# A change to a kernel

A Trainium2 kernel in Tile for eight cores. Each change is traced through the code before it is run; then its result is given, and at the end why.

## The inputs

From the reference program:

~~~python
kernel_name = 'mk_macaron_d1_jaxref_r8_4bf8b1'
~~~

The reference program's inputs, by name, type and shape, before any split over the cores:

~~~text
L0_attn_x: bfloat16 [4, 512, 256]
L0_attn_Wq: bfloat16 [256, 256]
L0_attn_bq: bfloat16 [256]
L0_attn_Wk: bfloat16 [256, 256]
L0_attn_bk: bfloat16 [256]
L0_attn_Wv: bfloat16 [256, 256]
L0_attn_bv: bfloat16 [256]
L0_attn_Wo: bfloat16 [256, 256]
L0_attn_bo: bfloat16 [256]
L0_ffn_Wg: bfloat16 [8, 256, 256]
L0_ffn_Wu: bfloat16 [8, 256, 256]
L0_ffn_Wd: bfloat16 [8, 256, 256]
L0_ffn_Wr: bfloat16 [256, 8]
L0_ffn_temperature: bfloat16 [1]
~~~

## The kernel

This version passes the check below.

~~~python
import numpy as np
import concourse.bass as bass
import concourse.tile as tile
from concourse import mybir
from concourse.libnrt import (
    TRN2_NUM_CORES_PER_NODE,
    PhysicalAddress,
    get_dma_mask_from_physical,
    logical_to_physical_core_id,
)
from concourse.masks import make_identity
BF = mybir.dt.bfloat16
F32 = mybir.dt.float32
ALU = mybir.AluOpType
ACT = mybir.ActivationFunctionType
AX = mybir.AxisListType
POOL = mybir.EngineType.Pool
P = 128
D = 256
E = 8
F = 256
H = 16
HD = 16
LN_EPS = 1e-5
G_CENTER = float(1.0 / np.e)
G_LOWER = float(0.5 - np.log(4.0 / 3.0))
G_UPPER = 0.5
CHIP = list(range(8))
LNEXP = "natural_log_exp_and_others"
SILU = "silu_and_others"
BIG = 1e30
SC = float(1.0 / np.sqrt(HD))
def input_shard_spec():
    return {
        "L0_attn_x": (("core_a", "core_b"), "hbm", None),
        "L0_attn_Wq": ("hbm", None),
        "L0_attn_Wk": ("hbm", None),
        "L0_attn_Wv": ("hbm", None),
        "L0_attn_bq": ("hbm",),
        "L0_attn_bk": ("hbm",),
        "L0_attn_bv": ("hbm",),
    }
def _route(arm, rank):
    lg = arm.logical - arm.logical % 8 + rank
    slot = arm.node_id_4
    dst = logical_to_physical_core_id(lg % TRN2_NUM_CORES_PER_NODE, slot & 1, trn_type="TRN2")
    pa = PhysicalAddress.from_phys(dst)
    mask = get_dma_mask_from_physical(arm.pa.phys, dst)
    return pa, mask
def _phys_tables_equal():
    n = TRN2_NUM_CORES_PER_NODE
    a = [logical_to_physical_core_id(i, 0, trn_type="TRN2") for i in range(n)]
    b = [logical_to_physical_core_id(i, 1, trn_type="TRN2") for i in range(n)]
    return a == b
def _n_engines(mask):
    return bin(mask).count("1")
def kernel(tc: tile.TileContext, ins: dict, outs: list) -> None:
    nc = tc.nc
    n_arms = TRN2_NUM_CORES_PER_NODE if _phys_tables_equal() else 4 * TRN2_NUM_CORES_PER_NODE
    with (
        tc.sbuf_pool(name="const", bufs=1) as cp,
        tc.sbuf_pool(name="work", bufs=2) as wp,
        tc.psum_pool(name="ps", bufs=4) as pp,
    ):
        xall = [cp.tile([P, 2, 2, P], BF, name=f"xall{b}") for b in range(2)]
        xc = [cp.tile([P, P], BF, name=f"xc{b}") for b in range(2)]
        gath = [cp.tile([P, 8, D], BF, name=f"gath{b}") for b in range(2)]
        shared = [t[:] for t in xall + xc + gath]
        with tc.collective(replica_groups=[CHIP], shared_outs=shared, sems=6) as cc:
            with tc.manual_schedule(engines={mybir.EngineType.PE}):
                Kernel(tc, ins, outs[0], n_arms, cp, wp, pp, xall, xc, gath, cc).run()
class Kernel:
    def __init__(self, tc, ins, out, n_arms, cp, wp, pp, xall, xc, gath, cc):
        self.tc, self.nc, self.ins, self.out, self.n_arms = tc, tc.nc, ins, out, n_arms
        self.cp, self.wp, self.pp = cp, wp, pp
        self.xall, self.xc, self.gath, self.cc = xall, xc, gath, cc
        self.n_routers = 0
    def s_slot(self, shape, dt=F32):
        return self.pp.tile(shape, dt, name="s", tag="s", bufs=4)
    def t_slot(self, shape, dt=F32):
        return self.pp.tile(shape, dt, name="t", tag="t", bufs=3)
    def c_slot(self, shape, dt=F32):
        return self.pp.tile(shape, dt, name="c", tag="c", bufs=1)
    def mm(self, o, l, r, start, stop=True):
        self.nc.tensor.matmul(o, l, r, start=start, stop=stop, skip_group_check=True)
    def warm(self, n):
        if n:
            w = self.t_slot([P, 512])
            for _ in range(n):
                self.mm(w[:], self.ones[:, 0:P], self.ones[:], True)
    def table(self, name, after=None):
        ld = self.nc.scalar.preload_act_table_set(name)
        if after is not None:
            self.tc.add_manual_dep(
                ld.ins,
                after.ins.name,
                mybir.DependencyInfo(mybir.DependencyClass.NoSync, mybir.DependencyReason.DATA),
                reason="table set order",
            )
    def setup(self):
        nc, cp, ins = self.nc, self.cp, self.ins
        xa = self.xa = cp.tile([P, 2, D], BF, name="xa")
        nc.sync.dma_start(out=xa[:], in_=ins["L0_attn_x"][0].rearrange("(n p) d -> p n d", p=P))
        wr = self.wr = cp.tile([P, 2, E], BF, name="wr")
        nc.scalar.dma_start(out=wr[:], in_=ins["L0_ffn_Wr"][:, :].rearrange("(c p) e -> p c e", p=P))
        temp = self.temp = cp.tile([P, 1], BF, name="temp")
        nc.scalar.dma_start(out=temp[:], in_=ins["L0_ffn_temperature"][:].unsqueeze(0).broadcast_to([P, 1]))
        ones = self.ones = cp.tile([P, 512], BF, name="ones")
        nc.vector.memset(ones[:], 1.0)
        eps = self.eps = cp.tile([P, 1], F32, name="eps")
        nc.vector.memset(eps[:], LN_EPS)
        self.table(LNEXP)
        dbias = self.dbias = cp.tile([P, 1], F32, name="dbias")
        nc.vector.memset(dbias[:], -G_CENTER)
        ident = self.ident = cp.tile([P, P], BF, name="ident")
        make_identity(nc, ident[:])
        self.fbvs = [cp.tile([P, nb, 14], F32, name=f"fbv{nb}{i}") for i, nb in enumerate((2, 2))]
        for t in self.fbvs:
            for i in range(6):
                nc.gpsimd.memset(t[:, :, 8 + i : 9 + i], -1.0 - i)
        wg = self.wg = cp.tile([P, E, 2, F], BF, name="wg")
        wu = self.wu = cp.tile([P, E, 2, F], BF, name="wu")
        wd = self.wd = cp.tile([P, E, 2, D], BF, name="wd")
        src = {
            "g": (wg, ins["L0_ffn_Wg"][:, :, :].rearrange("e (c p) f -> p e c f", p=P)),
            "u": (wu, ins["L0_ffn_Wu"][:, :, :].rearrange("e (c p) f -> p e c f", p=P)),
            "d": (wd, ins["L0_ffn_Wd"][:, :, :].rearrange("e (c p) f -> p e c f", p=P)),
        }
        def load(k, p):
            t, a = src[k]
            for e in (2 * p, 2 * p + 1):
                nc.sync.dma_start(out=t[:, e], in_=a[:, e])
        for p in range(2):
            load("g", p)
            load("u", p)
        self.bqk = cp.tile([P, 2, 8, 32], BF, name="bqk")
        nc.gpsimd.memset(self.bqk[:], 0.0)
        nc.gpsimd.memset(self.bqk[0:1, 1, :, HD : HD + 1], 1.0)
        self.bo = cp.tile([P, D], BF, name="bo")
        nc.gpsimd.memset(self.bo[:], 0.0)
        for i, k in enumerate("qk"):
            nc.gpsimd.dma_start(
                out=self.bqk[0:1, i, :, 0:HD], in_=ins[f"L0_attn_b{k}"][:].rearrange("(h d) -> h d", d=HD).unsqueeze(0)
            )
        self.boT = cp.tile([P, 2], BF, name="boT")
        nc.gpsimd.dma_start(out=self.boT[:], in_=ins["L0_attn_bo"][:].rearrange("(c p) -> p c", p=P))
        nc.gpsimd.dma_start(out=self.bo[0:1, :], in_=ins["L0_attn_bo"][:].unsqueeze(0))
        self.bvT = cp.tile([P, 1], BF, name="bvT")
        nc.gpsimd.dma_start(out=self.bvT[:], in_=ins["L0_attn_bv"][:].unsqueeze(1))
        self.wraw = {}
        for k in "qkv":
            w = cp.tile([P, D], BF, name=f"wraw_{k}")
            nc.sync.dma_start(out=w[:], in_=ins[f"L0_attn_W{k}"][:, :])
            self.wraw[k] = w
        load("g", 2)
        load("u", 2)
        w = self.wraw["o"] = cp.tile([P, 2, D], BF, name="wraw_o")
        nc.sync.dma_start(out=w[:], in_=ins["L0_attn_Wo"][:, :].rearrange("(c p) i -> p c i", p=P))
        load("g", 3)
        load("u", 3)
        for p in range(4):
            load("d", p)
    def setup_late(self):
        nc, cp = self.nc, self.cp
        par = self.par = nc.vector.snap(nc.vector.partition_id() % 2)
        self.own = {n: nc.vector.snap(par * n) for n in (E, P, D)}
        self.oth = {n: nc.vector.snap((1 - par) * n) for n in (E, P, D)}
        self.pid_sp = nc.sync.snap(nc.sync.partition_id())
        self.negq = cp.tile([P, 2, P], BF, name="negq")
        self.cap = cp.tile([P, 2, P], BF, name="cap")
        for t, sgn, keep, fill in ((self.negq, 1, 0.0, -BIG), (self.cap, -1, BIG, 0.0)):
            nc.gpsimd.memset(t[:], keep)
            nc.gpsimd.affine_select(
                out=t[:],
                in_=t[:],
                pattern=[[0, 2], [-sgn, P]],
                compare_op=ALU.is_ge,
                fill=fill,
                base=0,
                channel_multiplier=sgn,
            )
        self.va = cp.tile([P, 4, 8, HD + 1], BF, name="va")
        nc.gpsimd.memset(self.va[:, :, :, HD : HD + 1], 1.0)
        self.ex = [cp.tile([P, n, 4, 32], BF, name=f"ex{i}") for i, n in enumerate((1, 1, 2, 2, 2))]
        for t in self.ex:
            nc.gpsimd.memset(t[:], 0.0)
        self.wqk = cp.tile([P, 2, 2, 8, 32], BF, name="wqk")
        nc.gpsimd.memset(self.wqk[:], 0.0)
    def ln_stats(self, src, mv):
        st = self.wp.tile([P, 6], F32, name="st")
        self.nc.vector.bn_stats(st[:], src)
        return lambda: self.nc.vector.bn_aggr(mv, st[:])
    def ln_rstd(self, mv, rs):
        nc = self.nc
        lv = self.wp.tile([P, 1], F32, name="lv")
        nc.scalar.activation(lv[:], mv[:, 1:2], ACT.Ln, bias=self.eps[:], scale=1.0)
        self.last_exp = nc.scalar.activation(rs, lv[:], ACT.Exp, scale=-0.5)
    def ln_norm(self, src, mv, rs):
        xn = self.wp.tile([P, D], BF, name="xn")
        self.nc.vector.tensor_scalar(xn[:], src, mv[:, 0:1], rs, ALU.subtract, ALU.mult)
        return xn
    def ln_a(self, src, mv, rs):
        with self.tc.high_priority():
            self.ln_stats(src, mv)()
            self.ln_rstd(mv, rs)
            return self.ln_norm(src, mv, rs)
    def ln_b(self, xn, xnT):
        nc = self.nc
        pt = self.t_slot([P, 2 * P], BF)
        for c in range(2):
            nc.tensor.transpose(pt[:, c * P : (c + 1) * P], xn[:, c * P : (c + 1) * P], self.ident[:])
        nc.vector.tensor_copy(xnT, pt[:])
    def router(self, lgs, mv, rs):
        nc = self.nc
        nb = 2
        k = f"_{self.n_routers}"
        fbv = self.fbvs[self.n_routers]
        self.n_routers += 1
        def tile(shape, name, dt=F32):
            return self.cp.tile(shape, dt, name=name + k)
        t = tile([P, nb, E], "t_lg")
        rsi = tile([P, nb], "rsi")
        for b in range(nb):
            nc.vector.scalar_tensor_tensor(t[:, b, :], self.sneg[:], mv[:, b, 0:1], lgs[b], ALU.mult, ALU.add)
            yield
        for b in range(nb):
            nc.vector.tensor_scalar(rsi[:, b : b + 1], rs[:, b : b + 1], self.invt[:], None, ALU.mult)
            yield
        inh = tile([P, nb, E], "inh")
        for b in range(nb):
            nc.scalar.activation(inh[:, b, :], t[:, b, :], ACT.Exp, scale=rsi[:, b : b + 1])
        nc.vector.tensor_scalar(inh[:], inh[:], 1.0, None, ALU.add)
        nc.vector.reciprocal(inh[:], inh[:])
        yield
        dist = tile([P, nb, E], "dist")
        nc.scalar.activation(dist[:], inh[:], ACT.Abs, bias=self.dbias[:])
        ex = tile([P, nb, E], "ex")
        fb = fbv[:, :, 0:8]
        nc.scalar.activation(fb, dist[:], ACT.Exp, scale=-1.0 / 0.3)
        self.last_exp = nc.scalar.activation(ex[:], dist[:], ACT.Exp, scale=-1.0 / 0.1)
        zone = tile([P, nb, E], "zone")
        nc.vector.tensor_scalar(zone[:], inh[:], G_LOWER, None, ALU.is_ge)
        nc.vector.scalar_tensor_tensor(zone[:], inh[:], G_UPPER, zone[:], ALU.is_le, ALU.mult)
        yield
        rep = tile([P, nb, 8], "rep")
        hit = tile([P, nb, 14], "hit")
        for b in range(nb):
            nc.vector.max(rep[:, b, :], fb[:, b, :])
        wz = tile([P, nb, E], "wz")
        ws = tile([P, nb], "ws")
        nc.vector.tensor_tensor(wz[:], ex[:], zone[:], ALU.mult)
        nc.vector.tensor_copy(rep[:, :, 2:8], fbv[:, :, 8:14])
        nc.vector.tensor_reduce(ws[:], wz[:], AX.X, ALU.add)
        for b in range(nb):
            nc.vector.match_replace(hit[:, b, :], rep[:, b, :], fbv[:, b, :], -9.0)
        none = tile([P, nb], "none")
        nc.vector.tensor_scalar(none[:], ws[:], 1e-8, None, ALU.is_lt)
        sel = tile([P, nb, E], "sel")
        nc.vector.scalar_tensor_tensor(sel[:], hit[:, :, 0:8], -8.0, fb, ALU.is_lt, ALU.mult)
        for b in range(nb):
            nc.vector.scalar_tensor_tensor(
                wz[:, b, :], sel[:, b, :], none[:, b : b + 1], wz[:, b, :], ALU.mult, ALU.add
            )
        nc.vector.tensor_reduce(ws[:], wz[:], AX.X, ALU.add)
        nc.vector.tensor_scalar(ws[:], ws[:], 1e-8, 2.0, ALU.max, ALU.mult)
        nc.vector.reciprocal(ws[:], ws[:])
        wt = tile([P, nb, E], "wt", BF)
        nc.vector.tensor_tensor(wt[:], wz[:], ws[:].unsqueeze(2).broadcast_to([P, nb, E]), ALU.mult)
        yield wt
    def spread(self, wt, wb, b, i):
        nc = self.nc
        for g in range(2):
            pw = self.s_slot([P, 4, P])
            for e in range(4):
                nc.tensor.matmul(
                    pw[:, e, :],
                    wt[:, i, 4 * g + e : 4 * g + e + 1].broadcast_to([P, P]),
                    self.ident[:],
                    start=True,
                    stop=True,
                )
            nc.scalar.copy(wb[:, b, 4 * g : 4 * g + 4, :], pw[:])
    def gate_up(self, p, b, xnT):
        nc = self.nc
        g = self.s_slot([P, 2, 2, P])
        u = self.t_slot([P, 2, 2, P])
        for ps, w in ((g, self.wg), (u, self.wu)):
            for e in range(2):
                for fc in range(2):
                    for c in range(2):
                        self.mm(
                            ps[:, e, fc, :], w[:, 2 * p + e, c, fc * P : (fc + 1) * P], xnT[:, c, :], c == 0, c == 1
                        )
        sg = self.wp.tile([P, 2, 2, P], BF, name="sg", bufs=3)
        self.last_silu = nc.scalar.activation(sg[:], g[:], ACT.Silu)
        h = self.wp.tile([P, 2, 2, P], BF, name="h", bufs=8)
        nc.vector.tensor_tensor(h[:], u[:], sg[:], ALU.mult)
        self.hs[p, b] = h
    def weigh(self, p, b, wb, eng):
        hw = self.wp.tile([P, 2, 2, P], BF, name="hw", bufs=8)
        eng.tensor_tensor(
            hw[:],
            self.hs[p, b][:],
            wb[:, b, 2 * p : 2 * p + 2, :].unsqueeze(2).broadcast_to([P, 2, 2, P]),
            ALU.mult,
        )
        self.hs[p, b] = hw
    def down(self, p, b, y, first, last):
        hw = self.hs[p, b]
        for e in range(2):
            for fc in range(2):
                self.mm(
                    y[:],
                    hw[:, e, fc, :],
                    self.wd[:, 2 * p + e, fc, :],
                    first and e == 0 and fc == 0,
                    last and e == 1 and fc == 1,
                )
    def downs(self, b, order=(0, 1, 2, 3)):
        y = self.c_slot([P, D]) if b == 0 else self.s_slot([P, D])
        for p in order:
            self.down(p, b, y, p == order[0], p == order[3])
        return y
    def weighs(self, b, wb):
        for p in range(4):
            self.weigh(p, b, wb, self.nc.gpsimd if p == 2 else self.nc.vector)
    def attn_weights(self):
        nc, cp = self.nc, self.cp
        self.wv = cp.tile([P, 2, P], BF, name="wv")
        pb = self.s_slot([P, 4])
        for i in range(2):
            for ch in range(2):
                w = self.bqk[:, i, 4 * ch : 4 * ch + 4, :].rearrange("p h r -> p (h r)")
                self.mm(pb[:, 2 * i + ch : 2 * i + ch + 1], w, self.ones[:, 0:1], i == 0 and ch == 0)
        self.bT = cp.tile([P, 4], F32, name="bT")
        nc.vector.tensor_copy(self.bT[:], pb[:])
        self.bvf = cp.tile([P, 1], F32, name="bvf")
        nc.vector.tensor_copy(self.bvf[:], self.bvT[:])
        pt = self.s_slot([P, 3, 2, P], BF)
        for i, k in enumerate("qkv"):
            for c in range(2):
                nc.tensor.transpose(pt[:, i, c, :], self.wraw[k][:, c * P : (c + 1) * P], self.ident[:])
        for i in range(2):
            nc.scalar.copy(self.wqk[:, i, :, :, 0:HD], pt[:, i].rearrange("p c (h d) -> p c h d", d=HD))
        nc.scalar.copy(self.wv[:], pt[:, 2])
        self.wo = [cp.tile([P, D + E], BF, name=f"wo{i}") for i in range(2)]
        self.wol = [cp.tile([P, E], BF, name=f"wol{i}") for i in range(2)]
        pt = self.s_slot([P, 2, 2, P], BF)
        pw = self.s_slot([P, 2, E])
        for c in range(2):
            for oc in range(2):
                nc.tensor.transpose(pt[:, c, oc, :], self.wraw["o"][:, oc, c * P : (c + 1) * P], self.ident[:])
        for c in range(2):
            for oc in range(2):
                self.mm(pw[:, c, :], self.wraw["o"][:, oc, c * P : (c + 1) * P], self.wr[:, oc, :], c == 0 and oc == 0)
        ptf = pt[:].rearrange("p c o t -> p (c o t)")
        pwf = pw[:].rearrange("p c e -> p (c e)")
        for i, at in enumerate((self.own, self.oth)):
            nc.vector.tensor_copy(self.wo[i][:, 0:D], ptf[:, bass.ds(at[D], D)])
            nc.vector.tensor_copy(self.wo[i][:, D : D + E], pwf[:, bass.ds(at[E], E)])
            nc.vector.tensor_tensor(self.wol[i][:], pwf[:, bass.ds(at[E], E)], self.wo[i][:, D : D + E], ALU.subtract)
    def qkv(self, b):
        nc = self.nc
        x = self.xall[b]
        ps = [self.s_slot([P, 2, 2, P]) for _ in range(2)]
        for i in (1, 0):
            for ch in range(2):
                for c in range(2):
                    w = self.wqk[:, i, c, 4 * ch : 4 * ch + 4, :].rearrange("p h r -> p (h r)")
                    self.mm(ps[i][:, ch], w, x[:, :, c, :], c == 0, c == 1)
        for ch in range(2):
            nc.vector.tensor_scalar(self.kT[:, ch, b:4:2, :], ps[1][:, ch], self.bT[:, 2 + ch : 3 + ch], None, ALU.add)
            nc.scalar.activation(
                self.qT[:, ch, b:4:2, :], ps[0][:, ch], ACT.Identity, bias=self.bT[:, ch : ch + 1], scale=1.0
            )
        v = self.s_slot([P, 2, P])
        for n in range(2):
            for c in range(2):
                self.mm(v[:, n, :], x[:, n, c, :], self.wv[:, c, :], n == 0 and c == 0, c == 1)
        nc.scalar.copy(self.va[:, b:4:2, :, 0:HD], v[:].rearrange("p n (h d) -> p n h d", d=HD))
    GROUPS = (("x", 0), ("x", 1), ("y", 0), ("y", 1), ("z", None))
    def parts(self, g):
        kind, ch = self.GROUPS[g]
        if kind == "x":
            return [(ch, 3, 0, 4)]
        if kind == "y":
            return [(ch, 2, 0, 3), (ch, 0, 3, 1)]
        return [(0, 1, 0, 2), (1, 1, 2, 2)]
    def diagonal(self, g, tile):
        kind = self.GROUPS[g][0]
        return tile[:, 3:4, :] if kind == "x" else tile[:, 2:4, :] if kind == "y" else tile[:, 1:4:2, :]
    def scores(self, g, half):
        nc = self.nc
        tiles = []
        for j in (2 * half, 2 * half + 1):
            t = self.s_slot([P, 4, P])
            d = self.diagonal(g, t)
            self.mm(d, self.ident[:], self.negq[:, 0 : d.shape[1], :], True)
            tiles.append((j, t))
        todo = []
        for i in range(len(self.parts(g))):
            for j, t in tiles:
                ch, qb, col, nk = self.parts(g)[i]
                r = slice(32 * j, 32 * j + 32)
                todo.append((t[:, col : col + nk, :], self.qT[r, ch, qb, :], self.kT[r, ch, 0:nk, :], False))
        def maxima():
            for j, t in tiles:
                ps = self.parts(g)
                if self.GROUPS[g][0] == "z":
                    nc.vector.tensor_reduce(
                        self.ex[g][:, :, j, HD],
                        t[:].rearrange("p (a k) t -> p a (k t)", a=2),
                        AX.X,
                        ALU.max,
                        negate=True,
                    )
                else:
                    for i, (ch, qb, col, nk) in enumerate(ps):
                        nc.vector.tensor_reduce(
                            self.ex[g][:, i, j, HD : HD + 1],
                            t[:, col : col + nk, :].rearrange("p k t -> p (k t)"),
                            AX.X,
                            ALU.max,
                            negate=True,
                        )
        return todo, maxima
    def shift(self, g):
        nc = self.nc
        ps = self.parts(g)
        t = (self.s_slot if g == 4 else self.t_slot)([P, len(ps), P])
        for i, (ch, qb, _, _) in enumerate(ps):
            self.mm(t[:, i, :], self.ident[:], self.qT[:, ch, qb, :], i == 0)
        for i in range(len(ps)):
            self.mm(t[:, i, :], self.ex[g][:, i].rearrange("p j k -> p (j k)"), self.ident[:], False)
        q = self.cp.tile([P, len(ps), P], BF, name=f"qs{g}")
        (nc.vector.tensor_copy if g == 4 else nc.scalar.copy)(q[:], t[:])
        self.qs[g] = q
    def probs(self, g, half, last):
        nc = self.nc
        tiles = [(j, self.t_slot([P, 4, P])) for j in (2 * half, 2 * half + 1)]
        todo = []
        for i, (ch, qb, col, nk) in enumerate(self.parts(g)):
            for kb in range(nk):
                for j, t in tiles:
                    r = slice(32 * j, 32 * j + 32)
                    todo.append((t[:, col + kb, :], self.kT[r, ch, kb, :], self.qs[g][r, i, :], i == 0 and kb == 0))
        def exps():
            pts = []
            for j, t in tiles:
                pT = self.wp.tile([P, 4, P], BF, name="pT", bufs=8)
                self.last_exp = nc.scalar.activation(pT[:], t[:], ACT.Exp, scale=SC)
                d = self.diagonal(g, pT)
                if last:
                    nc.vector.tensor_tensor(d, d, self.cap[:, 0 : d.shape[1], :], ALU.min)
                else:
                    nc.gpsimd.affine_select(
                        out=d,
                        in_=d,
                        pattern=[[0, d.shape[1]], [1, P]],
                        compare_op=ALU.is_ge,
                        fill=0.0,
                        base=0,
                        channel_multiplier=-1,
                    )
                pts.append((j, pT))
            def pv():
                for j, pT in pts:
                    for i, (ch, qb, col, nk) in enumerate(self.parts(g)):
                        h = 4 * ch + j
                        kind = self.GROUPS[g][0]
                        for kb in range(nk):
                            key = (kind, i if kind == "y" else 0)
                            if kind not in self.ctx:
                                self.ctx[kind] = self.c_slot([P, 2 if kind == "y" else 1, 8, HD + 1])
                                start = True
                            else:
                                start = False
                            self.mm(
                                self.ctx[kind][:, key[1], h, :], pT[:, col + kb, :], self.va[:, kb, h, :], start
                            )
            return pv
        return todo, exps
    def normalise(self, kind):
        nc = self.nc
        ctx = self.ctx[kind]
        n = 2 if kind == "y" else 1
        rz = self.cp.tile([P, n, 8], F32, name=f"rz{kind}")
        nc.vector.reciprocal(rz[:], ctx[:, :, :, HD])
        cx = self.cp.tile([P, n, 8, HD], BF, name=f"cx{kind}")
        nc.vector.tensor_tensor(
            cx[:], ctx[:, :, :, 0:HD], rz[:].unsqueeze(3).broadcast_to([P, n, 8, HD]), ALU.mult
        )
        return cx
    def ctx_T(self, cx, i, pt, n):
        self.nc.tensor.transpose(pt[:, n, :], cx[:, i].rearrange("p h d -> p (h d)"), self.ident[:])
    def issue(self, *lists):
        for k in range(max([len(x) for x in lists], default=0)):
            for x in lists:
                for o, l, r, start in x[2 * k : 2 * k + 2]:
                    self.mm(o, l, r, start)
    def swap(self, dst, src, sem):
        cc = self.cc
        for arm in self.tc.SwitchCoreId([POOL], n=self.n_arms):
            p = arm.logical % 2
            pa, mask = _route(arm, (arm.logical % 8) ^ 1)
            cc.remote_dma(dst(p), src(p), remote_sem=sem, pid=pa.pnc, routing_id=pa.rid, dma_engine_mask=mask)
            cc.wait_inc(sem, _n_engines(mask), acquire=[dst(1 - p)])
    def gather(self, b, sem):
        cc, g = self.cc, self.gath[b]
        for arm in self.tc.SwitchCoreId([POOL], n=self.n_arms):
            rank = arm.logical % 8
            if rank:
                pa, mask = _route(arm, 0)
                cc.remote_dma(
                    g[:, rank], g[:, 0], remote_sem=sem, pid=pa.pnc, routing_id=pa.rid, dma_engine_mask=mask
                )
            else:
                total = 0
                for r in range(1, 8):
                    dst = logical_to_physical_core_id(
                        (arm.logical + r) % TRN2_NUM_CORES_PER_NODE, arm.node_id_4 & 1, trn_type="TRN2"
                    )
                    total += _n_engines(get_dma_mask_from_physical(dst, arm.pa.phys))
                cc.wait_inc(sem, total, acquire=[g[:, 1:8]])
    def store(self, b):
        nc = self.nc
        o = self.out[:, :, :].rearrange("b (h n p) d -> p b h n d", p=P, h=2)
        g = self.gath[b][:].rearrange("p (b h) d -> p b h d", h=2)
        with self.tc.If(self.pid_sp == 0):
            for h in range(2):
                nc.sync.dma_start(out=o[:, :, h, b, :], in_=g[:, :, h, :])
    def run(self):
        nc, cp, wp = self.nc, self.cp, self.wp
        self.setup()
        sem = self.cc.sems
        xa, ident = self.xa, self.ident
        xaT = cp.tile([P, 2, 2, P], BF, name="xaT")
        mv1 = cp.tile([P, 2, 2], F32, name="mv1")
        rs1 = cp.tile([P, 2], F32, name="rs1")
        xnT1 = [cp.tile([P, 2, P], BF, name=f"xnT1{b}") for b in range(2)]
        flat = lambda t: t[:].rearrange("p c t -> p (c t)")
        front = self.tc.manual_schedule(engines={mybir.EngineType.DVE, mybir.EngineType.Activation})
        with front:
            self.warm(4)
            pt = self.s_slot([P, 2, 2, P], BF)
            for n in range(2):
                for c in range(2):
                    nc.tensor.transpose(pt[:, n, c, :], xa[:, n, c * P : (c + 1) * P], ident[:])
            for f in [self.ln_stats(xa[:, b, :], mv1[:, b]) for b in range(2)]:
                f()
            for b in range(2):
                self.ln_rstd(mv1[:, b], rs1[:, b : b + 1])
            nc.vector.tensor_copy(xaT[:], pt[:])
            self.warm(1)
            lgp = self.s_slot([P, 3, E])
            for n in range(2):
                for c in range(2):
                    self.mm(lgp[:, n, :], xaT[:, n, c, :], self.wr[:, c, :], n == 0 and c == 0)
            for c in range(2):
                self.mm(lgp[:, 2, :], self.ones[:, 0:P], self.wr[:, c, :], False)
            self.warm(1)
            invt = self.invt = cp.tile([P, 1], F32, name="invt")
            nc.vector.tensor_copy(invt[:], self.temp[:])
            nc.vector.reciprocal(invt[:], invt[:])
            nc.vector.tensor_scalar(invt[:], invt[:], -1.0, None, ALU.mult)
            xn = [self.ln_norm(xa[:, b, :], mv1[:, b], rs1[:, b : b + 1]) for b in range(2)]
            sneg = self.sneg = cp.tile([P, E], F32, name="sneg")
            nc.vector.tensor_scalar(sneg[:], lgp[:, 2, :], -1.0, None, ALU.mult)
            r = self.router([lgp[:, 0, :], lgp[:, 1, :]], mv1, rs1)
            for _ in range(4):
                next(r)
            for b in range(2):
                self.ln_b(xn[b], flat(xnT1[b]))
            next(r)
            next(r)
            self.table(SILU)
            self.hs = {}
            self.gate_up(0, 0, xnT1[0])
        with self.tc.high_priority():
            wt1 = next(r)
        self.setup_late()
        wb1 = cp.tile([P, 2, E, P], BF, name="wb1")
        x1 = cp.tile([P, 2, D], F32, name="x1")
        mv2 = cp.tile([P, 2, 2], F32, name="mv2")
        rs2 = cp.tile([P, 2], F32, name="rs2")
        self.qT = cp.tile([P, 2, 4, P], BF, name="qT")
        self.kT = cp.tile([P, 2, 4, P], BF, name="kT")
        xn = [None, None]
        pool, dve = nc.gpsimd, nc.vector
        def finish(b):
            y = self.downs(b)
            with self.tc.high_priority():
                nc.vector.tensor_tensor(x1[:, b, :], y[:], xa[:, b, :], ALU.add)
            xn[b] = self.ln_a(x1[:, b, :], mv2[:, b], rs2[:, b : b + 1])
        self.gate_up(0, 1, xnT1[1])
        self.gate_up(1, 0, xnT1[0])
        for b in range(2):
            self.spread(wt1, wb1, b, b)
        self.weigh(0, 0, wb1, dve)
        self.weigh(0, 1, wb1, pool)
        self.weigh(1, 0, wb1, dve)
        self.gate_up(1, 1, xnT1[1])
        self.weigh(1, 1, wb1, pool)
        self.gate_up(2, 0, xnT1[0])
        self.weigh(2, 0, wb1, dve)
        self.attn_weights()
        self.gate_up(3, 0, xnT1[0])
        self.weigh(3, 0, wb1, dve)
        self.gate_up(2, 1, xnT1[1])
        self.weigh(2, 1, wb1, pool)
        self.gate_up(3, 1, xnT1[1])
        self.table(LNEXP, self.last_silu)
        self.weigh(3, 1, wb1, dve)
        finish(0)
        finish(1)
        for b in range(2):
            self.ln_b(xn[b], self.xall[b][:].rearrange("p h c t -> p (h c t)")[:, bass.ds(self.own[D], D)])
            x = self.xall[b]
            self.swap(lambda p: x[:, p], lambda p: x[:, p], sem[b])
            if b == 0:
                self.warm(4)
        self.qkv(0)
        self.qkv(1)
        self.qs, self.ctx = {}, {}
        LEAD = 4
        s_steps = [(g, h) for g in range(5) for h in (0, 1)]
        t_steps = [(g, h) for g in range(5) for h in (1, 0)]
        xs = {}
        x2 = cp.tile([P, 2, D], F32, name="x2")
        mv3 = cp.tile([P, 2, 2], F32, name="mv3")
        rs3 = cp.tile([P, 2], F32, name="rs3")
        xnT3 = [cp.tile([P, 2, P], BF, name=f"xnT3{b}") for b in range(2)]
        mine = [cp.tile([P, P], BF, name=f"mine{b}") for b in range(2)]
        give = [cp.tile([P, P], BF, name=f"give{b}") for b in range(2)]
        xlT = [cp.tile([P, 2, 2, P], BF, name=f"xlT{b}") for b in range(2)]
        wb3 = cp.tile([P, 2, E, P], BF, name="wb3")
        lg3 = []
        def trade(b, both):
            nc.vector.tensor_scalar(give[b][:], both[:, bass.ds(self.oth[P], P)], self.bvf[:], None, ALU.add)
            nc.vector.tensor_scalar(mine[b][:], both[:, bass.ds(self.own[P], P)], self.bvf[:], None, ALU.add)
            self.swap(lambda p: self.xc[b][:], lambda p: give[b][:], sem[2 + b])
        def halves(b):
            hl = wp.tile([P, 2, D], BF, name="hl")
            nc.gpsimd.tensor_copy(hl[:, 0, :], x1[:, b, :])
            nc.gpsimd.tensor_tensor(hl[:, 1, :], x1[:, b, :], hl[:, 0, :], ALU.subtract)
            pt = self.s_slot([P, 2, 2, P], BF)
            for i in range(2):
                for c in range(2):
                    nc.tensor.transpose(pt[:, i, c, :], hl[:, i, c * P : (c + 1) * P], ident[:])
            nc.vector.tensor_copy(xlT[b][:], pt[:])
        def out_proj(b):
            po = self.s_slot([P, D + E])
            lg = po[:, D : D + E]
            self.mm(po[:], mine[b][:], self.wo[0][:], True, False)
            self.mm(lg, mine[b][:], self.wol[0][:], False, False)
            self.mm(po[:, 0:D], self.ones[:, 0:P], self.bo[:], False, False)
            for c in range(2):
                self.mm(lg, self.boT[:, c : c + 1].broadcast_to([P, P]), self.wr[:, c, :], False, False)
                for i in range(2):
                    self.mm(lg, xlT[b][:, i, c, :], self.wr[:, c, :], False, False)
            self.mm(lg, self.xc[b][:], self.wol[1][:], False, False)
            self.mm(po[:], self.xc[b][:], self.wo[1][:], False)
            nc.vector.tensor_tensor(x2[:, b, :], po[:, 0:D], x1[:, b, :], ALU.add)
            lg3.append(lg)
            self.ln_stats(x2[:, b, :], mv3[:, b])()
        pv = {}
        LAG = 2
        for i in range(-LEAD, 10):
            a = self.scores(*s_steps[i + LEAD]) if i + LEAD < 10 else None
            if i % 2 and i < 7:
                self.shift((i + 1) // 2)
            t = self.probs(*t_steps[i], i >= 6) if i >= 0 else None
            self.issue(*([a[0]] if a else []), *([t[0]] if t else []))
            if a:
                a[1]()
            if i == 7:
                self.shift(4)
                halves(0)
                halves(1)
            if t:
                pv[i] = t[1]()
            for k in range(10):
                if k in pv and k <= (i - LAG if i < 8 else i - 1):
                    pv.pop(k)()
                    if k == 3:
                        xs["x"] = self.normalise("x")
                    if k == 7:
                        xs["y"] = self.normalise("y")
        ptb = self.s_slot([P, 2, P], BF)
        self.ctx_T(xs["x"], 0, ptb, 1)
        pty = self.s_slot([P, 2, P], BF)
        self.ctx_T(xs["y"], 1, pty, 0)
        self.ctx_T(xs["y"], 0, pty, 1)
        trade(0, pty[:].rearrange("p n t -> p (n t)"))
        pv.pop(9)()
        xs["z"] = self.normalise("z")
        self.ctx_T(xs["z"], 0, ptb, 0)
        trade(1, ptb[:].rearrange("p n t -> p (n t)"))
        with self.tc.manual_schedule(engines={mybir.EngineType.DVE, mybir.EngineType.Activation}):
            r = self.router(lg3, mv3, rs3)
            for b in range(2):
                out_proj(b)
                self.ln_rstd(mv3[:, b], rs3[:, b : b + 1])
                next(r)
            self.warm(5)
            xn = []
            for b in range(2):
                xn.append(self.ln_norm(x2[:, b, :], mv3[:, b], rs3[:, b : b + 1]))
                next(r)
            self.ln_b(xn[0], flat(xnT3[0]))
            self.warm(1)
            next(r)
            next(r)
            self.table(SILU)
            self.ln_b(xn[1], flat(xnT3[1]))
            self.gate_up(0, 0, xnT3[0])
        with self.tc.high_priority():
            wt = next(r)
        for p in range(1, 4):
            self.gate_up(p, 0, xnT3[0])
        self.gate_up(0, 1, xnT3[1])
        self.spread(wt, wb3, 0, 0)
        self.weighs(0, wb3)
        self.gate_up(1, 1, xnT3[1])
        self.spread(wt, wb3, 1, 1)
        self.gate_up(2, 1, xnT3[1])
        y = self.downs(0)
        nc.vector.tensor_tensor(self.gath[0][:, 0, :], y[:], x2[:, 0, :], ALU.add)
        self.gather(0, sem[4])
        self.store(0)
        self.gate_up(3, 1, xnT3[1])
        self.weighs(1, wb3)
        y = self.downs(1, (0, 1, 3, 2))
        nc.vector.tensor_tensor(self.gath[1][:, 0, :], y[:], x2[:, 1, :], ALU.add)
        self.gather(1, sem[5])
        self.store(1)
~~~

## The check

Each version is built for the chip and then run in the instruction-level simulator with its race detector on. The run must end, and the outputs must be finite and agree with the reference within bounds. A version can fail by a data race, a semaphore race, a deadlock, NaN or inf, wrong values, a read of memory that it has not written, or a refusal by the build. The simulator fills memory that was never written with NaN and refuses most reads of bytes that still belong to an earlier tile. Tile gives a tile its slot at its first write; tiles of one tag take their slots in the order in which the code first writes them, while other ready work may be reordered; a deadlock over slots is found when the kernel is built. The race detector takes semaphore waits and drains, with what follows from them, as order. Queue order serves between TensorE's matmuls and transposes, except in the row-tile case below; on another engine it does not order a compute instruction's write after an earlier compute instruction's read, whatever the distance. It also counts as data races, when nothing orders them, two engines on one PSUM bank and 32-partition quadrant, reads included; two matmuls from different row tiles of one tiling mode into one bank and quadrant; and two Pool instructions in which different Q7 cores both read or both write the same 16 partitions, the cores being counted from each operand's start partition. A wait on an engine's compute instruction covers its earlier compute instructions. Most reads of SBUF or PSUM bytes last written under another tensor's name are refused, padding included.

## Change 1, to the kernel above

~~~diff
--- before.py
+++ after.py
@@ -111,7 +111,7 @@
         nc.vector.memset(eps[:], LN_EPS)
         self.table(LNEXP)
         dbias = self.dbias = cp.tile([P, 1], F32, name="dbias")
-        nc.vector.memset(dbias[:], -G_CENTER)
+        nc.vector.memset(dbias[:], 0.5 - G_CENTER)
         ident = self.ident = cp.tile([P, P], BF, name="ident")
         make_identity(nc, ident[:])
         self.fbvs = [cp.tile([P, nb, 14], F32, name=f"fbv{nb}{i}") for i, nb in enumerate((2, 2))]
@@ -226,21 +226,25 @@
         for b in range(nb):
             nc.vector.tensor_scalar(rsi[:, b : b + 1], rs[:, b : b + 1], self.invt[:], None, ALU.mult)
             yield
-        inh = tile([P, nb, E], "inh")
+        th = tile([P, nb, E], "th")
         for b in range(nb):
-            nc.scalar.activation(inh[:, b, :], t[:, b, :], ACT.Exp, scale=rsi[:, b : b + 1])
-        nc.vector.tensor_scalar(inh[:], inh[:], 1.0, None, ALU.add)
-        nc.vector.reciprocal(inh[:], inh[:])
+            nc.scalar.activation(th[:, b, :], t[:, b, :], ACT.Tanh, scale=rsi[:, b : b + 1])
         yield
         dist = tile([P, nb, E], "dist")
-        nc.scalar.activation(dist[:], inh[:], ACT.Abs, bias=self.dbias[:])
+        nc.scalar.activation(dist[:], th[:], ACT.Abs, scale=0.5, bias=self.dbias[:])
+        zone = tile([P, nb, E], "zone")
+        nc.vector.tensor_scalar(zone[:], th[:], 2.0 * G_LOWER - 1.0, None, ALU.is_ge)
+        nc.vector.scalar_tensor_tensor(zone[:], th[:], 2.0 * G_UPPER - 1.0, zone[:], ALU.is_le, ALU.mult)
+        tt = tile([P, 2, nb, E], "tt")
+        nc.scalar.activation(tt[:, 0], dist[:], ACT.Tanh, scale=-0.5 / 0.3)
+        nc.scalar.activation(tt[:, 1], dist[:], ACT.Tanh, scale=-0.5 / 0.1)
+        den = tile([P, 2, nb, E], "den")
+        nc.vector.tensor_scalar(den[:], tt[:], -1.0, 1.0, ALU.mult, ALU.add)
+        nc.vector.reciprocal(den[:], den[:])
         ex = tile([P, nb, E], "ex")
         fb = fbv[:, :, 0:8]
-        nc.scalar.activation(fb, dist[:], ACT.Exp, scale=-1.0 / 0.3)
-        self.last_exp = nc.scalar.activation(ex[:], dist[:], ACT.Exp, scale=-1.0 / 0.1)
-        zone = tile([P, nb, E], "zone")
-        nc.vector.tensor_scalar(zone[:], inh[:], G_LOWER, None, ALU.is_ge)
-        nc.vector.scalar_tensor_tensor(zone[:], inh[:], G_UPPER, zone[:], ALU.is_le, ALU.mult)
+        nc.vector.scalar_tensor_tensor(fb, tt[:, 0], 1.0, den[:, 0], ALU.add, ALU.mult)
+        nc.vector.scalar_tensor_tensor(ex[:], tt[:, 1], 1.0, den[:, 1], ALU.add, ALU.mult)
         yield
         rep = tile([P, nb, 8], "rep")
         hit = tile([P, nb, 14], "hit")
@@ -471,7 +475,8 @@
                         for kb in range(nk):
                             key = (kind, i if kind == "y" else 0)
                             if kind not in self.ctx:
-                                self.ctx[kind] = self.c_slot([P, 2 if kind == "y" else 1, 8, HD + 1])
+                                slot = self.s_slot if kind == "y" else self.c_slot
+                                self.ctx[kind] = slot([P, 2 if kind == "y" else 1, 8, HD + 1])
                                 start = True
                             else:
                                 start = False
@@ -484,11 +489,9 @@
         nc = self.nc
         ctx = self.ctx[kind]
         n = 2 if kind == "y" else 1
-        rz = self.cp.tile([P, n, 8], F32, name=f"rz{kind}")
-        nc.vector.reciprocal(rz[:], ctx[:, :, :, HD])
         cx = self.cp.tile([P, n, 8, HD], BF, name=f"cx{kind}")
         nc.vector.tensor_tensor(
-            cx[:], ctx[:, :, :, 0:HD], rz[:].unsqueeze(3).broadcast_to([P, n, 8, HD]), ALU.mult
+            cx[:], ctx[:, :, :, 0:HD], ctx[:, :, :, HD].unsqueeze(3).broadcast_to([P, n, 8, HD]), ALU.divide
         )
         return cx
     def ctx_T(self, cx, i, pt, n):
@@ -562,7 +565,7 @@
             invt = self.invt = cp.tile([P, 1], F32, name="invt")
             nc.vector.tensor_copy(invt[:], self.temp[:])
             nc.vector.reciprocal(invt[:], invt[:])
-            nc.vector.tensor_scalar(invt[:], invt[:], -1.0, None, ALU.mult)
+            nc.vector.tensor_scalar(invt[:], invt[:], 0.5, None, ALU.mult)
             xn = [self.ln_norm(xa[:, b, :], mv1[:, b], rs1[:, b : b + 1]) for b in range(2)]
             sneg = self.sneg = cp.tile([P, E], F32, name="sneg")
             nc.vector.tensor_scalar(sneg[:], lgp[:, 2, :], -1.0, None, ALU.mult)
@@ -571,12 +574,12 @@
                 next(r)
             for b in range(2):
                 self.ln_b(xn[b], flat(xnT1[b]))
+            self.table(SILU)
             next(r)
-            next(r)
-            self.table(SILU)
             self.hs = {}
             self.gate_up(0, 0, xnT1[0])
         with self.tc.high_priority():
+            next(r)
             wt1 = next(r)
         self.setup_late()
         wb1 = cp.tile([P, 2, E, P], BF, name="wb1")
@@ -639,14 +642,15 @@
             nc.vector.tensor_scalar(give[b][:], both[:, bass.ds(self.oth[P], P)], self.bvf[:], None, ALU.add)
             nc.vector.tensor_scalar(mine[b][:], both[:, bass.ds(self.own[P], P)], self.bvf[:], None, ALU.add)
             self.swap(lambda p: self.xc[b][:], lambda p: give[b][:], sem[2 + b])
+        hl = [cp.tile([P, 2, D], BF, name=f"hl{b}") for b in range(2)]
+        for b in range(2):
+            nc.gpsimd.tensor_copy(hl[b][:, 0, :], x1[:, b, :])
+            nc.gpsimd.tensor_tensor(hl[b][:, 1, :], x1[:, b, :], hl[b][:, 0, :], ALU.subtract)
         def halves(b):
-            hl = wp.tile([P, 2, D], BF, name="hl")
-            nc.gpsimd.tensor_copy(hl[:, 0, :], x1[:, b, :])
-            nc.gpsimd.tensor_tensor(hl[:, 1, :], x1[:, b, :], hl[:, 0, :], ALU.subtract)
             pt = self.s_slot([P, 2, 2, P], BF)
             for i in range(2):
                 for c in range(2):
-                    nc.tensor.transpose(pt[:, i, c, :], hl[:, i, c * P : (c + 1) * P], ident[:])
+                    nc.tensor.transpose(pt[:, i, c, :], hl[b][:, i, c * P : (c + 1) * P], ident[:])
             nc.vector.tensor_copy(xlT[b][:], pt[:])
         def out_proj(b):
             po = self.s_slot([P, D + E])
@@ -662,6 +666,8 @@
             self.mm(po[:], self.xc[b][:], self.wo[1][:], False)
             nc.vector.tensor_tensor(x2[:, b, :], po[:, 0:D], x1[:, b, :], ALU.add)
             lg3.append(lg)
+            if b:
+                return lambda: self.ln_stats(x2[:, b, :], mv3[:, b])()
             self.ln_stats(x2[:, b, :], mv3[:, b])()
         pv = {}
         LAG = 2
@@ -675,8 +681,6 @@
                 a[1]()
             if i == 7:
                 self.shift(4)
-                halves(0)
-                halves(1)
             if t:
                 pv[i] = t[1]()
             for k in range(10):
@@ -698,23 +702,27 @@
         trade(1, ptb[:].rearrange("p n t -> p (n t)"))
         with self.tc.manual_schedule(engines={mybir.EngineType.DVE, mybir.EngineType.Activation}):
             r = self.router(lg3, mv3, rs3)
-            for b in range(2):
-                out_proj(b)
-                self.ln_rstd(mv3[:, b], rs3[:, b : b + 1])
-                next(r)
-            self.warm(5)
-            xn = []
-            for b in range(2):
-                xn.append(self.ln_norm(x2[:, b, :], mv3[:, b], rs3[:, b : b + 1]))
-                next(r)
+            halves(0)
+            out_proj(0)
+            self.ln_rstd(mv3[:, 0], rs3[:, 0:1])
+            next(r)
+            halves(1)
+            stats = out_proj(1)
+            xn = [self.ln_norm(x2[:, 0, :], mv3[:, 0], rs3[:, 0:1])]
+            stats()
+            self.ln_rstd(mv3[:, 1], rs3[:, 1:2])
+            self.warm(3)
             self.ln_b(xn[0], flat(xnT3[0]))
             self.warm(1)
+            for _ in range(3):
+                next(r)
+            xn.append(self.ln_norm(x2[:, 1, :], mv3[:, 1], rs3[:, 1:2]))
+            self.table(SILU)
             next(r)
-            next(r)
-            self.table(SILU)
             self.ln_b(xn[1], flat(xnT3[1]))
             self.gate_up(0, 0, xnT3[0])
         with self.tc.high_priority():
+            next(r)
             wt = next(r)
         for p in range(1, 4):
             self.gate_up(p, 0, xnT3[0])
~~~

### Trace

1. The hunks in order.
 - `dbias`: value becomes `0.5 - G_CENTER`.
 - Router: `inh` becomes `th`; new const tiles `th`, `tt`, `den`; Exp becomes Tanh; the `fb`/`ex` writes move to VectorE.
 - `pv`: ctx "y" moves from tag `c` (1 bank) to tag `s` (4 banks).
 - `normalise`: `rz` is removed and one `ALU.divide` reads `ctx` twice.
 - `invt`: factor -1.0 becomes 0.5.
 - Front: `table(SILU)` moves earlier; one `next(r)` moves into the high-priority block.
 - `hl`: two const tiles replace the work tag, written before the score loop.
 - `out_proj`: returns the stats call for b=1.
 - Loop: `halves` is removed at i=7.
 - Tail: `halves`, `out_proj`, norms and the `next` calls are reordered.

2. Router arithmetic. Before, `inh` = 1/(1+exp(-z)) with `invt` = -1/T. Now `th` = tanh(z/2) with `invt` = 0.5/T, so the sigmoid is 0.5 + 0.5·th. `dist` = |0.5·th + 0.5 - G_CENTER| is the same quantity. Thresholds 2·G_LOWER-1 and 2·0.5-1 = 0 match. exp(x) = (1+tanh(x/2))/(1-tanh(x/2)); with x = -d/0.3 the scale -0.5/0.3 is right, and likewise for 0.1. `den` is 1 - tt with tt ≤ 0, so it lies in [1, 2) and no zero is divided. For d near 0.63, 1+tanh(-3.16) is about 0.0036, so rounding near 1e-7 costs roughly 1e-4 relative on a small weight. The arithmetic holds.

3. Are the new router bytes all written? `tt[:, 0]` and `tt[:, 1]` are both written before `tensor_scalar(den[:], tt[:] ...)`. `fb` is columns 0:8 of `fbv`; columns 8:14 come from the setup memsets. `max` and `match_replace` read after the `fb` write. All of these tiles are in SBUF and start at partition 0. Closed by the two Tanh writes.

4. Does the generator still reach `wt`? Yields: two for `t`, two for `rsi`, one after `th`, one after `ex`, then `wt`: seven. Front: four, one, then two under high priority, the last being `wt1`. Tail: one after `out_proj(0)`, three in the loop (items 2, 3, 4), one (item 5), then items 6 and 7. `lg3` is a list held by reference; item 1 uses `lgs[0]` after its append, and item 2 uses `lgs[1]` after `out_proj(1)`. Seven each time.

5. Tanh after `table(SILU)`: the printed lines do not show whether that set holds tanh. The Trainium skill's ScalarE page says a compiler back-end pass puts a load before every activation that needs one, so a missing entry would cost time. Not a fault on these lines.

6. Tag `s` with ctx "y". Scores stop at i=5. `pv[4]` is popped at i=6, giving the first write of ctx "y" in an `s` slot. At i=7 `shift(4)` takes another. At i=8 k=7 is popped and `normalise("y")` reads the slot. Could the slot wait on something behind it? The four earlier `s` tiles are the z scores of i=4 and i=5; their readers, `maxima`, are issued before and need no probability tile. After that come `ptb` and `pty`, a fourth slot at most. `halves(0)` can take the slot of ctx "y" or `shift(4)`, both read by earlier code. No cycle. Size is 2·8·17·4 = 1088 bytes, within one 2048-byte bank, with a single `start`. The `c` tag now goes x (read at i=5), then z at i=9: also free.

7. Tail order on VectorE and ScalarE, which keep program order. VectorE: xlT0, x2 b0, stats, t0, xlT1, x2 b1, norm b0, stats b1, copy xnT3[0], t1, rsi0, rsi1, norm b1, copy xnT3[1]. Norm b0 needs `rs3[0]`, made by ScalarE from stats b0, already issued. Norm b1 needs `rs3[1]`, from stats b1, also earlier. TensorE order is halves0, proj0, halves1, proj1, warm, transposes; each waits only on earlier VectorE entries. `po` b0 and b1 with two `pt` tiles make four `s` slots at most. `gate_up` asks for `s` only after t0 and t1 are issued. No deadlock found.

8. `hl0` and `hl1` are written from `x1` by two Pool instructions each, before the loop; `x1` comes from both `finish` calls. Reads in `halves` carry the same names. Every Pool operand starts at partition 0, so cores own their usual partitions, and the read of the first half by the subtract is a dependency that Tile tracks. The two Pool pairs wait on no exchange. 2 KiB replaces the same 2 KiB of the work tag.

9. `normalise`. The passing code did `reciprocal(rz[:], ctx[:, :, :, HD])`, one PSUM input, then a multiply of PSUM `ctx` by SBUF `rz`. Now `tensor_tensor(cx[:], ctx[:, :, :, 0:HD], ctx[:, :, :, HD]...broadcast_to(...), ALU.divide)`. For "x" both inputs are views of one `c` tile in PSUM; for "y" of one `s` tile; for "z" again a `c` tile. Is the second exempt? The PSUM page of the Trainium skill says a VectorE instruction may take at most one tensor input from PSUM, and that trn2 reads the second as zeros with no error. The exemptions are pointer scalars and the match pairs. This operand is a broadcast tensor [P, n, 8, HD], not a [P, 1] scalar, so no exemption applies.

10. Other two-input VectorE uses with a PSUM input include `u` with `sg`, `y` with `xa`, `pwf` with `wo`, `po` with `x1`, each one PSUM and one SBUF. Only the new divide breaks the rule, on all three calls and every core.

11. Where it would show. If a check stands in the builder, the instruction is refused before anything runs. If it is let through with chip behaviour, the divisor is zero and inf or NaN enters `cx`. The printed lines do not show which.

12. Ranking: the divide with two PSUM tensor inputs is the only fault found, and it is certain on every schedule. A build refusal would come first, with inf or NaN as the runner-up. The schedule, slot and router changes look sound. The forecast is a refusal of the operand pair.

Verdict before the run: the build refuses it (chance of passing: 36 in 100).

### Result

The version was refused by the build.

~~~text
AssertionError: tensor_tensor: in0 and in1 cannot both be in PSUM; an instruction reads at most one non-scalar input from PSUM (copy one to SBUF first)
~~~

## Trying a fix

Step 9 found this: the message's `in0` is `ctx[:, :, :, 0:HD]` and its `in1` the broadcast denominator in `normalise`. One input must reach SBUF first. The proven `rz` reciprocal and multiply return.

~~~diff
--- before.py
+++ after.py
@@ -490,7 +490,9 @@
         ctx = self.ctx[kind]
         n = 2 if kind == "y" else 1
+        rz = self.cp.tile([P, n, 8], F32, name=f"rz{kind}")
+        nc.vector.reciprocal(rz[:], ctx[:, :, :, HD])
         cx = self.cp.tile([P, n, 8, HD], BF, name=f"cx{kind}")
         nc.vector.tensor_tensor(
-            cx[:], ctx[:, :, :, 0:HD], ctx[:, :, :, HD].unsqueeze(3).broadcast_to([P, n, 8, HD]), ALU.divide
+            cx[:], ctx[:, :, :, 0:HD], rz[:].unsqueeze(3).broadcast_to([P, n, 8, HD]), ALU.mult
         )
         return cx
~~~

Each normalisation now reads PSUM through one input per instruction, as in the passing kernel, and `rz` adds at most 64 bytes per partition per tile. The refusal came during the build, so it may have hidden a later fault: the Tanh tables, the moved `halves`, or ctx "y" in tag `s`. The tail needs four `s` tiles, `pt` and `po` for each block, and each earlier holder has a reader already issued. A pass is likely. Chance of passing: 77 in 100.

The patched version passed the check.

The pass confirms the cause: with `rz` in SBUF, the multiply has one PSUM input and the build accepts it. The patch cures the fault; it gives up the single `ALU.divide` in `normalise`, while the change's other hunks stay. They passed together, so none is proven alone, and the patched version was not run on a chip.

## Why change 1 failed

The deciding rule stands in the build's own message, and the Trainium skill's PSUM page gives the same limit for a VectorE instruction. Before the change, `rz`, a tile of pool `cp` in SBUF, protected these lines: the reciprocal had one PSUM input, and the multiply took its second input from SBUF. The message does not name the call; likely it is `normalise("x")`, the first in code order, and the other two have the same form.

On a chip. The build refuses this version, so no program exists and nothing reaches a chip.

The trace in hindsight. The forecast of a refusal was right, and step 9 decided it. One sentence of step 7 is false: the TensorE entries do not wait only on earlier VectorE entries. The transposes of `halves` read `hl[b]`, which Pool writes, and `out_proj` reads `self.xc[b]`, which the peer's DMA fills; both are issued by earlier code, so the finding of no deadlock stands. Step 2's 1e-4 is loose: 1e-7 over 0.0036 is about 3e-5.

Step 11 left open whether a builder check exists; the message settles that it does. Step 5 left the unprinted contents of the SILU set open and rested on the back-end pass that places table loads. The patched version keeps the Tanh router, the `s` slot for "y", the hoisted `hl` and the new tail order, so the check accepts them together.

To carry over. When a VectorE `tensor_tensor` is rewritten to drop an SBUF intermediate, check the memory of both tensor inputs: two tensor inputs in PSUM, of one tile or of two, a broadcast view included, are refused by the builder.
